# A change to a kernel

A Trainium2 kernel in raw Bass. Each change is traced through the code before it is run; then its result is given, and at the end why.

## The inputs

From the reference program:

~~~python
kernel_name = 'mk_gnn_resnorm_d1_gnn_r8_ec00a8'
~~~

The reference program's inputs, by name, type and shape:

~~~text
x: float32 [6250, 128]
src: int32 [200000]
dst: int32 [200000]
edge_attr_128: float32 [200000, 128]
L0_gnn_Wq: float32 [8, 128, 16]
L0_gnn_Wk: float32 [8, 128, 16]
L0_gnn_Wv: float32 [8, 128, 16]
L0_gnn_Wke: float32 [8, 128, 16]
L0_gnn_Wve: float32 [8, 128, 16]
L0_gnn_gq: float32 [8, 16]
L0_gnn_bq: float32 [8, 16]
L0_gnn_gk: float32 [8, 16]
L0_gnn_bk: float32 [8, 16]
L0_gnn_gv: float32 [8, 16]
L0_gnn_bv: float32 [8, 16]
L0_gnn_gke: float32 [8, 16]
L0_gnn_bke: float32 [8, 16]
L0_gnn_gve: float32 [8, 16]
L0_gnn_bve: float32 [8, 16]
L0_gnn_relk_W: float32 [32, 16]
L0_gnn_relk_b: float32 [16]
L0_gnn_relk_g: float32 [16]
L0_gnn_relk_beta: float32 [16]
L0_gnn_relv_W: float32 [32, 16]
L0_gnn_relv_b: float32 [16]
L0_gnn_relv_g: float32 [16]
L0_gnn_relv_beta: float32 [16]
L0_gnn_z_W: float32 [16, 16]
L0_gnn_z_b: float32 [16]
L0_gnn_z_g: float32 [16]
L0_gnn_z_beta: float32 [16]
~~~

## The kernel

This version passes the check below. Parts that the changes do not touch are left out, as marked.

~~~python
import numpy as np
import concourse.bass as bass
from concourse import mybir
from contextlib import ExitStack
P = 128
N, E, F, H, D = 6250, 200000, 128, 8, 16
C = D - 1
HC = H * C
TILES = 4
GE = TILES * P
GROUPS = -(-E // GE)
KT = -(-E // (P * P))
ROWS = KT * P
# ... lines 14 to 16 left out
BLOCKS = -(-N // P)
NODES = BLOCKS * P
LAST = N - (BLOCKS - 1) * P
EPS = 1e-5
AW = 2 * F
CHUNKS = P // H
CT = -(-(-(-E // P)) // CHUNKS)
# ... lines 24 to 30 stand in the diff
QROWS = N + P
BATCH = 3
BE = BATCH * GE
# ... lines 34 to 39 stand in the diff
def edge_attention(nc, a, out):
    f32, bf16, i32, u32 = mybir.dt.float32, mybir.dt.bfloat16, mybir.dt.int32, mybir.dt.uint32
    ctx = ExitStack()
    with ctx:
        def sb(name, shape, dt=f32):
            return ctx.enter_context(nc.sbuf_tensor(name, shape, dt))
        def dram(name, shape, dt=f32):
            return nc.dram_tensor(name, shape, dt, kind="Internal").ap()
        table = dram("node_table", [N, 2 * HC])
        q_rank = dram("q_by_rank", [QROWS, 3 * F], bf16)
        sums_d = dram("tile_sums", [SUM_ROWS, AW])
        qk_d = dram("edge_qk", [H, PLACES])
        fresh_d = dram("edge_fresh", [PLACES], bf16)
        lse_d = dram("edge_lse", [CE, P])
        feat_d = dram("rank_features", [3, ROWS * P], bf16)
        chain_d = dram("tile_chains", [ROWS])
        carry_d = dram("tile_carries", [ROWS], i32)
        rank_d = dram("tile_ranks", [ROWS], i32)
        rowtab_d = dram("tile_dst", [ROWS, P + 1])
        banks = ctx.enter_context(nc.psum_tensor("banks", [P, 8, 512], f32))
        bank = [banks[:, i, :] for i in range(8)]
        ident = sb("ident", [P, P])
        eps_c = sb("eps_c", [P, 1])
# ... lines 63 to 71 left out
        sum_idx = sb("sum_idx", [P, BLOCKS], i32)
        carry_idx = sb("carry_idx", [P, KT], i32)
        mid = ctx.enter_context(ExitStack())
        def sb_mid(name, shape, dt=f32):
            return mid.enter_context(nc.sbuf_tensor(name, shape, dt))
        w_node = sb_mid("w_node", [P, NW])
        w_edge = sb_mid("w_edge", [P, 4 * HC])
        table_bias = sb_mid("table_bias", [P, 2 * HC])
# ... lines 80 to 95 stand in the diff
    def __init__(self, nc):
        self.nc, self.scope, self.sems = nc, ExitStack(), []
    def sb(self, name, shape, dt=mybir.dt.float32):
        return self.scope.enter_context(self.nc.sbuf_tensor(name, shape, dt))
# ... lines 100 to 109 stand in the diff
    banks, bank, ident, table = t["banks"], t["bank"], t["ident"], t["table"]
    ph = Phase(nc)
    sb, sem = ph.sb, ph.sem
    PAIRS = BLOCKS // 2
    NP = PAIRS + 1
# ... lines 115 to 127 stand in the diff
    w_c = sb("w_c", [P, 5, F])
    w_ct = sb("w_ct", [P, 5, F])
# ... lines 130 to 133 left out
    small = sb("small", [P, 4 + D])
# ... lines 135 to 155 left out
    b_rep = sb("b_rep", [D, H, C])
    src_i = sb("src_i", [P, KT, P], i32)
# ... lines 158 to 169 stand in the diff
    corner = sb("corner", [1, P])
    sent = sb("sent", [P, 2])
    lastx = sb("lastx", [P, KT + 2])
    firstx = sb("firstx", [P, KT + 2])
# ... lines 174 to 180 stand in the diff
    prev_i = sb("prev_i", [P, KT], i32)
    prev_f = sb("prev_f", [P, KT])
    dump_i = sb("dump_i", [P, KT], i32)
    rank_o = sb("rank_o", [P, KT], i32)
    base = sb("base", [P, KT])
    key_i = sb("key_i", [P, 2, KT], i32)
    key_f = sb("key_f", [P, 4, KT])
    key_o = sb("key_o", [P, KT], i32)
    e16_i = sb("e16_i", [CHUNKS, 2], i32)
    e16 = sb("e16", [CHUNKS, 2])
    room_a = sb("room_a", [P, BLOCKS * (P + 1)])
# ... lines 192 to 206 stand in the diff
    lb_next = sb("lb_next", [P, BLOCKS])
# ... lines 208 to 229 left out
    s_lead, s_pool, s_pool2 = sem("pads_ready"), sem("pool_consts"), sem("pool_masks")
    s_w, s_sm, s_dst, s_src, s_e16 = sem("weights_loaded"), sem("small_loaded"), sem("dst_loaded"), sem("src_loaded"), sem("chunk_ends_loaded")
    s_chain = sem("dve_chain")
    s_rank, s_rl, s_lf, s_shift, s_diff, s_ge = (sem("ranks_ready"), sem("last_ranks"), sem("tile_ends"), sem("tile_ends_shifted"),
# ... lines 234 to 237 left out
    s_hit = [sem(f"tile_dst_gathered{i}") for i in range(SETS)]
    s_cnt, s_lb, s_lbn, s_here, s_pre, s_idx = (sem("edges_counted"), sem("first_edges_ready"), sem("next_edges"), sem("nodes_present"),
                                                sem("present_summed"), sem("rank_rows_ready"))
    s_nrow, s_nf = sem("rank_code_rows"), sem("rank_code_loaded")
# ... lines 242 to 248 stand in the diff
    s_srcf, s_srct, s_srcc = sem("src_floats"), sem("src_transposed"), sem("src_copied")
# ... lines 250 to 252 left out
    s_xt, s_xc, s_pr, s_sq, s_var, s_ln, s_r = (sem("nodes_xT"), sem("nodes_xT_copied"), sem("nodes_projected"),
# ... lines 254 to 260 stand in the diff
    x_ps = banks[:, 6, :]
    shift_ps, car_ps, e16_ps = bank[2][:, 0:KT + 3], bank[2][:, 3 * P:3 * P + 2], bank[2][:, 3 * P + 8:3 * P + 10]
    locT_ps = bank[2][0:1, P:3 * P]
    rel_ps, col_ps = bank[0][:, 0:4 * C + 4 + D], bank[0][:, P:P + 10]
# ... lines 265 to 277 stand in the diff
            rest = E - whole
            parts = lambda ap, lo, hi: ap[lo * ROWS:hi * ROWS].rearrange("(p e) -> p e", e=ROWS)
# ... lines 280 to 303 left out
            sp.dma_start(t["rowtab_d"].rearrange("(p k) e -> p (k e)", k=KT), flat(dst_x[:])).then_inc(s_rt, 16)
            sp.wait_ge(s_nrow, 5)
            sp.wait_ge(s_pool2, 1)
            for i in range(5):
                sp.dma_start(t["nfeat"][i:i + 1, :], nrow_b[:, i, :]).then_inc(s_nf, 16)
            for c in range(NP + 3):
# ... lines 310 to 316 left out
                if c == FEAT_AT + 2:
# ... lines 318 to 321 left out
                    sp.dma_start(t["feat_d"][:, whole:E].rearrange("i (o e) -> o i e", o=1),
                                 feat[KF_P:KF_P + 1].rearrange("p i k e -> p i (k e)")[:, :, 0:rest]).then_inc(s_st, 16)
                    sp.dma_start(t["feat_d"][:, E:E + FEAT_PAD].rearrange("i (o e) -> o i e", o=1), feat_pad[:]).then_inc(s_st, 16)
                if c == FRESH_AT + 1:
                    sp.wait_ge(s_fresh, 2)
                    sp.dma_start(t["fresh_d"][0:whole].rearrange("(p e) -> p e", e=ROWS), flat(flag_b[0:KF_P])).then_inc(s_st, 16)
                    sp.dma_start(t["fresh_d"][whole:E].rearrange("(o e) -> o e", o=1), flat(flag_b[KF_P:KF_P + 1])[:, 0:rest]).then_inc(s_st, 16)
                    sp.dma_start(t["fresh_d"][E:PLACES].rearrange("(o e) -> o e", o=1), flag_pad[:]).then_inc(s_st, 16)
                if c == KEY_AT + 1:
# ... lines 331 to 333 left out
                    sp.dma_start(t["chain_d"].rearrange("(p k) -> p k", k=KT), tq[:, 1, :]).then_inc(s_st, 16)
# ... lines 335 to 337 left out
                if c == ZEROS_AT:
                    sp.wait_ge(s_pool2, MASKS + 4)
                    sp.dma_start(t["q_rank"][N:N + P, :], zero_q[:]).then_inc(s_st, 16)
                    sp.dma_start(t["sums_d"][ZERO_ROW:SUM_ROWS, :].rearrange("(k p) c -> p k c", p=P), zero_s[:].unsqueeze(1).to_broadcast([P, 1 + KT, AW])).then_inc(s_st, 16)
                n = c - 3
                if pair(n):
                    b, nb, rows = pair(n)
                    sp.wait_ge(s_tb, n + 1)
                    sp.dma_start(table[P * b:P * b + nb * rows, :].rearrange("(b p) f -> p b f", p=rows), tb[0:rows, n % 3, 0:nb, :]).then_inc(s_tst[n % 3], 16)
# ... lines 347 to 351 left out
            sp.wait_ge(s_st, 16 * 9)
        @block.gpsimd
        def _(pool):
            g = nc.gpsimd
# ... lines 356 to 361 stand in the diff
            g.memset(ident[:], 0.0).then_inc(s_pool, 1)
# ... lines 363 to 370 stand in the diff
            g.memset(t["ones_row"][:], 1.0).then_inc(s_pool, 1)
# ... lines 372 to 377 stand in the diff
            g.memset(nrow_b[:, 1:3, :], -1.0).then_inc(s_pool, 1)
            g.memset(flag_pad[:], -BIG).then_inc(s_pool, 1)
# ... lines 380 to 398 stand in the diff
            g.affine_select(out=tri[:], in_=tri[:], compare_op=ALU.is_gt, fill=0.0, base=0,
                            pattern=[[1, P]], channel_multiplier=-1).then_inc(s_pool2, 1)
            g.iota(dump_i[:], pattern=[[1, KT]], base=ZERO_ROW + P, channel_multiplier=KT).then_inc(s_pool2, 1)
            g.memset(zero_q[:], 0.0).then_inc(s_pool2, 1)
            g.memset(zero_s[:], 0.0).then_inc(s_pool2, 1)
            last_tile = pool.alloc_register("last_tile")
            tiles_less_2 = pool.to_reg(ROWS - 2)
            pool.reg_add(last_tile, tiles_less_2, 1)
            for i, (b0, b1) in enumerate(PICKS):
# ... lines 408 to 410 left out
                for b in range(b0, b1):
# ... lines 412 to 417 stand in the diff
            pool.wait_ge(s_idx, 1)
            for n in range(NP):
# ... lines 420 to 423 left out
                for b2 in range(b, b + nb):
                    g.indirect_dma_start(out=t["q_rank"], out_offset=bass.IndirectOffsetOnAxis(ap=row_idx[0:rows, b2:b2 + 1].bitcast(u32), axis=0),
# ... lines 426 to 430 left out
        def _(dve):
            v = nc.vector
            done = [0]
            def link(ins):
                done[0] += 1
                ins.then_inc(s_chain, 1)
                dve.wait_ge(s_chain, done[0])
            flat = lambda ap: ap.rearrange("p k e -> p (k e)")
            v.memset(dst_i[96:P], FAR).then_inc(s_lead, 1)
# ... lines 440 to 442 left out
            v.tensor_copy(out=lastx[:, 2:KT + 2], in_=dst_i[:, :, P - 1]).then_inc(s_lf, 1)
            v.tensor_copy(out=firstx[:, 1:KT + 1], in_=dst_i[:, :, 0]).then_inc(s_lf, 1)
            dve.wait_ge(s_pool, 3)
            link(v.tensor_tensor(out=flag[:, :, 1:P], in0=dst_i[:, :, 1:P], in1=dst_i[:, :, 0:P - 1], op=ALU.not_equal))
            v.tensor_tensor_scan(out=flat(rank[:]), data0=flat(keep[:]), data1=flat(flag[:]), initial=0.0,
# ... lines 448 to 452 left out
            link(v.tensor_scalar(out=w_mean[:], in0=w_mean[:], scalar1=1.0 / D, scalar2=None, op0=ALU.mult))
# ... lines 454 to 467 stand in the diff
            link(v.tensor_tensor(out=tqx[:], in0=firstx[:], in1=lastx[:], op=ALU.is_equal))
# ... lines 469 to 472 left out
            link(v.scalar_tensor_tensor(out=tq[:, 4, :], in0=rlx[:, 0:KT], scalar=1.0, in1=linked, op0=ALU.add, op1=ALU.subtract))
# ... lines 474 to 480 left out
            dve.wait_ge(s_pool2, MASKS + 2)
# ... lines 482 to 491 left out
            link(v.tensor_copy(out=n_f[:], in_=n_i[:]))
# ... lines 493 to 497 left out
            v.tensor_tensor_scan(out=car_row[:, 1, 1:P + 1], data0=tot_row[:, 1, :], data1=tot_row[:, 1, :], initial=0.0, op0=ALU.max, op1=ALU.max).then_inc(s_row, 1)
# ... lines 499 to 508 stand in the diff
            v.tensor_copy(out=dst_x[:, :, P], in_=key_f[:, 0, :]).then_inc(s_fr, 1)
            v.tensor_copy(out=rank_o[:], in_=key_f[:, 0, :]).then_inc(s_ro, 1)
            link(v.tensor_scalar(out=base[:], in0=loc[:, 1, :], scalar1=car_ps[:, 1:2], scalar2=None, op0=ALU.max))
# ... lines 512 to 514 left out
            link(v.tensor_tensor(out=bdb[:], in0=m15, in1=basis[:].unsqueeze(1).to_broadcast([P, H, C]), op=ALU.mult))
# ... lines 516 to 534 left out
            v.tensor_tensor(out=zbd[:], in0=mask[:], in1=small[:, 4:4 + D].unsqueeze(1).to_broadcast([P, H, D]), op=ALU.mult).then_inc(s_mat, 1)
            tiles_of(1)
            tiles_of(2)
            dve.wait_ge(s_t, len(PICKS))
# ... lines 539 to 668 left out
        def _(act):
# ... lines 670 to 678 left out
            act.dma_start(rel_in[:, 2:4, :], a["relv_W"].rearrange("(t d) e -> e t d", t=2)).then_inc(s_sm, 16)
            for i, name in enumerate(("relk_b", "relv_b")):
# ... lines 681 to 692 stand in the diff
            act.wait_ge(s_rank, 1)
            sc_.activation(feat[:, 0, :, :], rank[:], ACT.Copy).then_inc(s_f0, 1)
            act.wait_ge(s_srct, 1)
            by_part = t["cols"][:].rearrange("e (p k) -> e k p", k=KT)
# ... lines 697 to 707 left out
            sc_.activation(by_head(t["table_bias"][:]), halves(bank[6][:, 2 * HC:4 * HC]), ACT.Copy).then_inc(s_wev, 1)
            sc_.activation(t["q_bias"][:], bank[2][:, P:2 * P], ACT.Copy).then_inc(s_wev, 1)
            sc_.activation(t["zfold"][:], bank[2][:, 2 * P:3 * P], ACT.Copy).then_inc(s_wev, 1)
            sc_.activation(by_head(t["w_edge"][:, 0:2 * HC]), halves(bank[7][:, 0:2 * HC]), ACT.Copy).then_inc(s_wev, 1)
            sc_.activation(by_head(t["w_edge"][:, 2 * HC:4 * HC]), halves(bank[7][:, 2 * HC:4 * HC]), ACT.Copy).then_inc(s_wev, 1)
            for c in range(NP + 5):
                n = c - 2
                if pair(n):
# ... lines 716 to 719 left out
                    sc_.activation(lnv[0:rows, 0:nb, :], var[0:rows, 0:nb, :], ACT.Ln, bias=t["eps_c"][0:rows, 0:1], scale=1.0 / D).then_inc(s_ln, 1)
# ... lines 721 to 745 left out
                if pair(n):
                    b, nb, rows = pair(n)
                    act.wait_ge(s_q, n + 1)
                    if n == 0:
                        act.wait_ge(s_t, len(PICKS))
                    sc_.activation(qp[0:rows, b:b + nb, 0:F], q[0:rows, n % 3, 0:nb, :], ACT.Copy).then_inc(s_1, 1)
                if c == FEAT_AT:
                    act.wait_ge(s_sqr, 1)
                    sc_.activation(feat[:, 1, :, :], sq_rank, ACT.Copy).then_inc(s_f1, 1)
# ... lines 755 to 761 stand in the diff
            nc.tensor.matmul(shift_ps[:, KT + 2:KT + 3], identx[:, 2:P + 2], firstx[:, 1:2], start=True, stop=True)
            pe.wait_ge(s_rl, 1)
            nc.tensor.matmul(shift_ps[:, KT + 1:KT + 2], identx[:, 0:P], rlx[:, KT:KT + 1], start=True, stop=True).then_inc(s_shift, 1)
            pe.wait_ge(s_wc, 1)
            for i in range(5):
                at = bank[0][:, i * F:(i + 1) * F] if i < 4 else bank[1][:, 0:F]
                last = nc.tensor.transpose(at, w_c[:, i, :], ident[:])
# ... lines 769 to 775 left out
            def pick(i):
                b0, b1 = PICKS[i]
# ... lines 778 to 780 left out
            pe.wait_ge(s_diff, 1)
# ... lines 782 to 785 left out
            nc.tensor.transpose(locT_ps[:, P:2 * P], loc[:, 1, KT - 1:KT], ident[:]).then_inc(s_locT, 1)
            pe.wait_ge(s_relt, 1)
            pe.wait_ge(s_sm, 16 * SMALLS)
            nc.tensor.transpose(col_ps, col_in[:], ident[0:10, 0:10]).then_inc(s_colT, 1)
# ... lines 790 to 819 left out
            pe.wait_ge(s_t, len(PICKS))
            pe.wait_ge(s_wev, 10)
            for c in range(NP + 1):
# ... lines 823 to 835 left out
                if pair(n):
# ... lines 837 to 840 left out
                    for c2 in range(nb):
                        last = nc.tensor.transpose(x_ps[:, c2 * F:c2 * F + rows], xb[0:rows, n % XR, c2, :], ident[0:rows, 0:rows])
                    last.then_inc(s_xt, 1)
                if c == LB_AT:
                    pe.wait_ge(s_lb, 1)
                    pe.wait_ge(s_pool2, MASKS + 1)
                    nc.tensor.matmul(lbn_ps, identx[:, 2:P + 2], lb[:, 0:BLOCKS], start=True, stop=False)
                    nc.tensor.matmul(lbn_ps, corner[:], lb[0:1, 1:BLOCKS + 1], start=False, stop=True).then_inc(s_lbn, 1)
# ... lines 849 to 866 stand in the diff
    yln = sb("e_yln", [P, TILES, 2 * H])
    yr = sb("e_yr", [P, 2, TILES, 2 * H])
    rows = sb("e_rows", [P, RR, TILES, 2 * HC])
    p = sb("e_p", [P, PR, TILES, H, 2, D])
    z = sb("e_z", [P, ZR, TILES, 3 * H, D])
# ... lines 872 to 883 left out
    s_ea = [sem(f"ea_loaded{i}") for i in range(EA)]
    s_ft = [sem(f"features_cols_loaded{i}") for i in range(FB)]
    s_q = [sem(f"q_loaded{i}") for i in range(QR)]
    s_ga = [sem(f"gathered{i}") for i in range(RR)]
    s_sst = [sem(f"sums_stored{i}") for i in range(AG)]
# ... lines 889 to 893 left out
    s_qx, s_pq, s_z, s_zl, s_zr = sem("q_expanded"), sem("pq_ready"), sem("z_summed"), sem("z_ln"), sem("z_rstd")
# ... lines 895 to 901 stand in the diff
        turns = (GROUPS - 1 - PEEL) // UNROLL
# ... lines 903 to 907 left out
    def use(x, i, ring):
        return (UNROLL // ring) * i + (x // ring + 1)
    def batch(x, i):
# ... lines 911 to 921 stand in the diff
            r_w = [sp.alloc_register(f"sp_first_rank{j}") for j in range(TILES)]
            def body(c, i, loop):
                if is_group(c, loop):
                    n, k = UNROLL * i + c, c % EA
                    if loop or c >= EA:
                        sp.wait_ge(s_tr, n - EA + 1)
                    if loop or c < GROUPS - 1:
                        sp.dma_start(ea[:, k, :, :],
                                     a["edge_attr_128"][bass.ds(GE * n, GE), :].rearrange("(j p) f -> p j f", p=P)).then_inc(s_ea[k], 16)
# ... lines 931 to 935 left out
                    if c % BATCH == 0:
                        b, kb = batch(c, i), (c // BATCH) % FB
                        if loop or c >= BATCH * FB:
                            used = c - BATCH * (FB - 1)
                            if loop:
                                sp.reg_alu(r_used, n, BATCH * (FB - 1), ALU.subtract)
# ... lines 942 to 951 stand in the diff
                    sp.reg_load(r_w, t["rank_i"][0:1, bass.ds(TILES * n, TILES)])
                    first = [sp.snap(r_w[j], min_val=0, max_val=N) for j in range(TILES)]
                    if loop or x >= QR:
                        sp.wait_ge(s_qx, n - QR + 1)
                    for j in range(TILES):
                        sp.dma_start(qw[:, k, j, :], t["q_rank"][bass.ds(first[j], P), :]).then_inc(s_q[k], 16)
# ... lines 958 to 963 left out
                if is_batch_end(x, loop):
                    b, kb, ng = batch(x, i), (x // BATCH) % 2, groups_in(x, loop)
                    sp.wait_ge(s_qktc, b + 1)
                    sp.dma_start(t["qk_d"][:, bass.ds(BE * b, GE * ng)].rearrange("h (t e) -> t h e", e=P), qkt[0:H * TILES * ng, kb, :]).then_inc(s_qst[kb], 16)
            every(sp, body, GROUPS + STORE_LAG)
            for k in range(AG):
                sp.wait_ge(s_sst[k], 16 * len(range(k, GROUPS, AG)))
# ... lines 971 to 973 left out
        def _(pe):
# ... lines 975 to 992 left out
            def body(c, i, loop):
                x = c - 4
                if is_group(x, loop):
                    n, kb = UNROLL * i + x, (x // BATCH) % FB
# ... lines 997 to 1003 left out
                    nc.tensor.matmul(misc, t["nfeat"][:], feat[:, kb, (x % BATCH) * GE:(x % BATCH + 1) * GE], start=True, stop=True).then_inc(s_ohtp, 1)
# ... lines 1005 to 1021 left out
                if is_group(x, loop):
                    n, k, kb = UNROLL * i + x, x % QR, (x // BATCH) % FB
# ... lines 1024 to 1028 left out
                        last = nc.tensor.matmul(misc[:, j * P:(j + 1) * P], feat[:, kb, at:at + P], t["nfeat"][:], start=True, stop=True)
# ... lines 1030 to 1057 left out
        def _(act):
# ... lines 1059 to 1065 left out
            def body(c, i, loop):
# ... lines 1067 to 1133 left out
                if is_batch_end(x, loop):
                    b, kb, ng = batch(x, i), (x // BATCH) % 2, groups_in(x, loop)
                    act.wait_ge(s_qkt, b + 1)
                    if loop or x // BATCH >= 2:
                        act.wait_ge(s_qst[kb], 16 * (2 * i + (x // BATCH) // 2))
                    nc.scalar.activation(qkt[0:H * TILES * ng, kb, :], misc[0:H * TILES * ng, 0:P], ACT.Copy).then_inc(s_qktc, 1)
            every(act, body, GROUPS + 9)
        @block.gpsimd
        def _(pool):
# ... lines 1143 to 1145 left out
            def body(c, i, loop):
                x = c - 3
                if is_group(x, loop):
                    n, k, kb = UNROLL * i + x, x % RR, (x // BATCH) % FB
                    pool.wait_ge(s_ft[kb], 32 * (i + (x // BATCH) // FB + 1))
                    if loop or x >= RR:
                        pool.wait_ge(s_pt, n - RR + 1)
                    pool.reg_add(last_node, nodes_less_2, 1)
                    for j in range(TILES):
                        at = (x % BATCH) * TILES + j
                        g.indirect_dma_start(out=rows[:, k, j, :], out_offset=None, in_=table,
                                             in_offset=bass.IndirectOffsetOnAxis(ap=gcol[:, kb, at:at + 1].bitcast(u32), axis=0),
                                             bounds_check=last_node, oob_is_err=True).then_inc(s_ga[k], 16)
            every(pool, body, GROUPS + 3)
# ... lines 1160 to 1166 stand in the diff
            def body(c, i, loop):
                x = c - 5
                if is_group(x, loop):
                    n, k = UNROLL * i + x, x % PR
                    dve.wait_ge(s_ga[x % RR], 64 * use(x, i, RR))
                    dve.wait_ge(s_p, n + 1)
                    v.tensor_tensor(out=p[:, k, :, :, :, 0:C].rearrange("p t h k c -> p (t h k) c"), in0=p[:, k, :, :, :, 0:C].rearrange("p t h k c -> p (t h k) c"),
                                    in1=rows[:, x % RR, :, :].rearrange("p t (h c) -> p (t h) c", c=C), op=ALU.add).then_inc(s_pt, 1)
# ... lines 1175 to 1182 left out
                if is_group(x, loop):
# ... lines 1184 to 1186 left out
                    if loop or x >= ZR:
                        dve.wait_ge(s_z, n - ZR + 1)
                        dve.wait_ge(s_qk, n - ZR + 1)
# ... lines 1190 to 1192 left out
                if is_group(x, loop):
                    n = UNROLL * i + x
                    dve.wait_ge(s_qk0, n + 1)
                    if loop or x >= HR:
                        dve.wait_ge(s_agg, 2 * (n - HR) + 2)
                        dve.wait_ge(s_qkt, batch(x - HR, i) + 1)
                    v.tensor_tensor(out=hh[:, x % HR, :, :, 1, C], in0=qk0[:], in1=z[:, x % ZR, :, 2 * H:3 * H, C], op=ALU.add).then_inc(s_qk, 1)
# ... lines 1200 to 1209 left out
                if is_group(x, loop):
# ... lines 1211 to 1215 left out
                    v.tensor_tensor(out=zw[:, x % 2, :, :, 1], in0=hh[:, x % HR, :, :, 1, C], in1=zw[:, x % 2, :, :, 0], op=ALU.mult).then_inc(s_w2, 1)
                x = c - 4
                if is_group(x, loop):
# ... lines 1219 to 1221 left out
                    if loop or x >= PR:
                        dve.wait_ge(s_h, n - PR + 1)
                        dve.wait_ge(s_psq, n - PR + 1)
# ... lines 1225 to 1229 left out
                if is_group(x, loop):
                    n, k = UNROLL * i + x, x % PR
                    dve.wait_ge(s_w2, n + 1)
                    v.tensor_tensor(out=hh[:, x % HR, :, :, :, 0:C].rearrange("p t h s c -> p (t h) s c"),
                                    in0=p[:, k, :, :, 1, 0:C].rearrange("p t h c -> p (t h) c").unsqueeze(2).to_broadcast([P, TILES * H, 2, C]),
                                    in1=zw[:, x % 2, :, :, :].rearrange("p t h s -> p (t h) s").unsqueeze(3).to_broadcast([P, TILES * H, 2, C]),
                                    op=ALU.mult).then_inc(s_h, 1)
                x = c - 2
                if is_group(x, loop):
                    n = UNROLL * i + x
                    dve.wait_ge(s_ysq, n + 1)
                    if loop or x >= 2:
# ... lines 1242 to 1248 stand in the diff
    ident, rows16, banks, bank = t["ident"], t["rows16"], t["banks"], t["bank"]
# ... lines 1250 to 1254 left out
    RS, LR = 4, 2
    PARTS = [(0, 1), (1, 4), (4, 9), (9, NSUB)]
    UNITS, HALF = 2 * KT, KT * P
    SETS = -(-UNITS // 4)
    NBK, EARLY = 4, 4
# ... lines 1260 to 1263 left out
    ph = Phase(nc)
    sb, sem = ph.sb, ph.sem
# ... lines 1266 to 1282 left out
    ge = ratio[:, RS - 1, 0:BLOCKS * (CHUNKS + 1)].rearrange("p (b c) -> p b c", c=CHUNKS + 1)
# ... lines 1284 to 1306 left out
    ring = lambda n: [blocks4(room(NBK * P)) for _ in range(n)]
# ... lines 1308 to 1310 left out
    small = lambda: room(NBK * H).rearrange("p (b h) -> p b h", h=H)
# ... lines 1312 to 1336 left out
    def turn(n):
        if not 0 <= n < TURNS:
            return None
# ... lines 1340 to 1346 stand in the diff
            g.memset(low, -BIG).then_inc(s_pre, 1)
            g.memset(firsts[:, KT - 1, :], 0.0).then_inc(s_k2, 1)
            g.iota(thr_i[:], pattern=[[CE, CHUNKS + 1]], base=0, channel_multiplier=0).then_inc(s_k, 1)
            g.iota(p_i[:, 0:1], pattern=[[0, 1]], base=0, channel_multiplier=1).then_inc(s_k, 1)
            g.iota(c_i[:], pattern=[[0, CB], [1, CHUNKS]], base=0, channel_multiplier=0).then_inc(s_k, 1)
            g.iota(b_i[:], pattern=[[1, CB], [0, H]], base=0, channel_multiplier=0).then_inc(s_k, 1)
# ... lines 1353 to 1419 left out
        def _(dve):
            v = nc.vector
            done = [0]
            def link(ins):
                done[0] += 1
                ins.then_inc(s_ch, 1)
                dve.wait_ge(s_ch, done[0])
            of = lambda ap: ap.rearrange("o (h c) -> o h c", h=H)
# ... lines 1428 to 1803 left out
        def _(pe):
# ... lines 1805 to 1872 left out
            for c in range(TURNS + 4):
# ... lines 1874 to 1891 left out
                if turn(n):
# ... lines 1893 to 1897 left out
                    for b in range(nb):
# ... lines 1899 to 1905 stand in the diff
    import concourse.bacc as _bacc
# ... lines 1907 to 1919 left out
~~~

## The check

Each version is built for the chip and then run in the instruction-level simulator with its race detector on. The run must end, and the outputs must be finite and agree with the reference within bounds. A version can fail by a data race, a semaphore race, a deadlock, NaN or inf, wrong values, a read of memory that it has not written, or a refusal by the build. The simulator fills memory that was never written with NaN and refuses most reads of bytes that still belong to an earlier tile.

## Change 1, to the kernel above

~~~diff
--- before.py
+++ after.py
@@ -24,7 +24,7 @@
 CE = CT * P
 PLACES = CHUNKS * CE
 BIG = 1.0e30
-FAR = 1000000
+FAR = 8000
 OUT_RANK = 256.0
 ZERO_ROW = GROUPS * GE
 SUM_ROWS = ZERO_ROW + P + ROWS
@@ -34,6 +34,8 @@
 BATCHES = -(-GROUPS // BATCH)
 FEAT_PAD = BATCHES * BE - E
 NW = 3 * HC + F + 2 * HC
+FB = 4
+ONES = 0x3F803F80
 UNROLL = 12
 PEEL = 24
 STORE_LAG = 12
@@ -80,16 +82,17 @@
         q_bias = sb_mid("q_bias", [P, F])
         cols = sb_mid("cols", [P, ROWS], i32)
         rank_i = sb_mid("first_rank", [1, ROWS], i32)
-        nfeat = sb_mid("rank_code", [5, P], bf16)
-        start(nc, a, dict(table=table, q_rank=q_rank, sums_d=sums_d, feat_d=feat_d, rowtab_d=rowtab_d, fresh_d=fresh_d, chain_d=chain_d,
+        nfeat = sb_mid("rank_code", [P, P], bf16)
+        feat = sb_mid("e_feat", [P, FB, BE], bf16)
+        sems = start(nc, a, dict(table=table, q_rank=q_rank, sums_d=sums_d, feat_d=feat_d, rowtab_d=rowtab_d, fresh_d=fresh_d, chain_d=chain_d,
                           carry_d=carry_d, rank_d=rank_d, banks=banks, bank=bank, ident=ident, eps_c=eps_c, one_c=one_c, rows16=rows16,
                           zfold=zfold, zb_row=zb_row, beta_row=beta_row, ones_row=ones_row, ends_f=ends_f, end_pos=end_pos,
                           first_pos=first_pos, sum_idx=sum_idx, carry_idx=carry_idx, w_node=w_node, w_edge=w_edge,
-                          table_bias=table_bias, q_bias=q_bias, cols=cols, rank_i=rank_i, nfeat=nfeat))
-        edges(nc, a, dict(table=table, q_rank=q_rank, sums_d=sums_d, qk_d=qk_d, feat_d=feat_d, banks=banks, ident=ident,
-                          w_edge=w_edge, cols=cols, rank_i=rank_i, nfeat=nfeat, eps_c=eps_c))
+                          table_bias=table_bias, q_bias=q_bias, cols=cols, rank_i=rank_i, nfeat=nfeat, feat=feat))
+        sems = edges(nc, a, dict(sems=sems, table=table, q_rank=q_rank, sums_d=sums_d, qk_d=qk_d, feat_d=feat_d, banks=banks, ident=ident,
+                          w_edge=w_edge, cols=cols, rank_i=rank_i, nfeat=nfeat, feat=feat, eps_c=eps_c))
         mid.close()
-        tail(nc, a, dict(qk_d=qk_d, fresh_d=fresh_d, lse_d=lse_d, sums_d=sums_d, chain_d=chain_d, banks=banks, bank=bank, ident=ident,
+        tail(nc, a, dict(sems=sems, qk_d=qk_d, fresh_d=fresh_d, lse_d=lse_d, sums_d=sums_d, chain_d=chain_d, banks=banks, bank=bank, ident=ident,
                          one_c=one_c, eps_c=eps_c, ends_f=ends_f, carry_idx=carry_idx, zfold=zfold, zb_row=zb_row, beta_row=beta_row,
                          ones_row=ones_row, rows16=rows16, end_pos=end_pos, first_pos=first_pos, sum_idx=sum_idx), out)
 class Phase:
@@ -100,10 +103,10 @@
     def sem(self, name):
         self.sems.append(self.nc.alloc_semaphore(name=name))
         return self.sems[-1]
-    def close(self):
+    def close(self, clear):
         self.scope.close()
-        self.nc.clear_and_free_semaphores(self.sems)
-        self.nc.all_engine_barrier()
+        if clear:
+            self.nc.clear_and_free_semaphores(clear)
 def start(nc, a, t):
     f32, bf16, i32, u32 = mybir.dt.float32, mybir.dt.bfloat16, mybir.dt.int32, mybir.dt.uint32
     ALU, ACT, AX = mybir.AluOpType, mybir.ActivationFunctionType, mybir.AxisListType
@@ -115,13 +118,13 @@
     assert BLOCKS % 2 == 1
     SLOTS = 4
     SETS = -(-BLOCKS // SLOTS)
-    PICKS = [(0, 12), (12, 36), (36, BLOCKS)]
+    PICKS = [(0, 16), (16, 34), (34, BLOCKS)]
     XR = 4
-    SET_AT = {5 * k // 4 + 2: k for k in range(SETS)}
-    LB_AT = 5 * (SETS - 1) // 4 + 3
-    FEAT_AT, FRESH_AT, KEY_AT = 3, 5, 7
+    SET_AT = {9 * k // 8: k for k in range(SETS)}
+    LB_AT = 9 * (SETS - 1) // 8 + 1
+    FEAT_AT, FRESH_AT, KEY_AT = 16, 18, 20
     RANK_AT = 1
-    ZEROS_AT = 9
+    ZEROS_AT = 15
     assert LB_AT < NP
     w_all = sb("w_all", [P, 5, F])
     w_mean = sb("w_mean", [P, 5 * H])
@@ -158,12 +161,12 @@
     src_f = src_i[:].bitcast(f32)
     dst_i = sb("dst_i", [P, KT, P], i32)
     dst_x = sb("dst_x", [P, KT, P + 1])
-    flag = sb("flag", [P, KT, P])
-    keep = sb("keep", [P, KT, P])
+    flag = sb("flag", [P, KT, P], bf16)
+    keep = sb("keep", [P, KT, P], bf16)
     rank = sb("rank", [P, KT, P])
     sq_rank = dst_i[:].bitcast(f32)
     feat = sb("feat", [P, 3, KT, P], bf16)
-    flag_b = keep[:].rearrange("p k e -> p (k e)")[:, 0:ROWS // 2].bitcast(bf16).rearrange("p (k e) -> p k e", e=P)
+    flag_b = keep
     flag_pad = sb("flag_pad", [1, PLACES - E], bf16)
     feat_pad = sb("feat_pad", [1, 3, FEAT_PAD], bf16)
     identx = sb("identx", [P, P + 2])
@@ -174,7 +177,8 @@
     rlx = sb("rlx", [P, KT + 1])
     tqx = sb("tqx", [P, KT + 2])
     tq = sb("tq", [P, 8, KT])
-    diff = sb("diff", [P, KT + 1])
+    step = sb("step", [P, KT])
+    diff = sb("diff", [P, 2 * KT + 1], bf16)
     loc = sb("loc", [P, 2, KT])
     tot_row = sb("tot_row", [1, 2, P])
     car_row = sb("car_row", [1, 2, P + 1])
@@ -192,15 +196,16 @@
     room_b = sb("room_b", [P, BLOCKS * 3 * F // 2])
     n_row_i = room_a[:, 0:NODES].bitcast(i32)
     hits = room_a[:].rearrange("p (b c) -> p b c", c=P + 1)
-    ge = room_b[:, 0:NODES]
+    ge = room_b[:].bitcast(bf16)[:, 0:NODES]
     qp = room_b[:].bitcast(bf16).rearrange("p (b f) -> p b f", f=3 * F)
     n_i = sb("n_i", [P, BLOCKS], i32)
     n_f = sb("n_f", [P, BLOCKS])
-    cmp_t = sb("cmp_t", [P, BLOCKS, KT])
+    cmp_room = sb("cmp_room", [P, BLOCKS * KT])
+    cmp_t = cmp_room[:].rearrange("p (b k) -> p b k", k=KT)
     t_f = sb("t_f", [P, BLOCKS])
     t_i = sb("t_i", [P, BLOCKS], i32)
     j_i = sb("j_i", [P, BLOCKS], i32)
-    cmp4 = sb("cmp4", [P, SLOTS, P])
+    cmp4 = cmp_room[:, 0:SLOTS * P].rearrange("p (b e) -> p b e", e=P)
     cnt = sb("cnt", [P, BLOCKS])
     w_of = sb("w_of", [P, BLOCKS])
     lb = t["first_pos"]
@@ -242,7 +247,7 @@
     s_f0, s_sqr, s_f1, s_f2, s_fresh = (sem("feature_rank"), sem("rank_squared"), sem("feature_high"), sem("feature_low"), sem("flags_ready"))
     s_ro, s_rst, s_ri, s_key, s_kst, s_ki = (sem("first_ranks_int"), sem("first_ranks_stored"), sem("first_ranks_loaded"), sem("keys_ready"),
                                              sem("keys_stored"), sem("keys_loaded"))
-    s_st = sem("tables_stored")
+    s_st, s_ring = sem("tables_stored"), sem("feature_ring_set")
     s_wc, s_wt, s_wtc = sem("weights_centred"), sem("weights_transposed"), sem("weights_T_copied")
     s_colT, s_col, s_e16f = sem("columns_T"), sem("columns_copied"), sem("chunk_ends_float")
     s_relt, s_rel, s_mat, s_prod, s_wev = (sem("rel_T_ready"), sem("rel_in_basis"), sem("matrices_ready"), sem("products"), sem("weights_ready"))
@@ -254,7 +259,7 @@
                                                 sem("nodes_squared"), sem("nodes_var"), sem("nodes_ln"), sem("nodes_rstd"))
     s_u, s_tb, s_qs, s_q = sem("nodes_scaled"), sem("nodes_table"), sem("nodes_q_scaled"), sem("nodes_q")
     s_1, s_r1, s_2, s_3 = sem("nodes_part1"), sem("nodes_rest1"), sem("nodes_part2"), sem("nodes_part3")
-    CONSTS, MASKS = 25 + C, 9
+    EDGES, CONSTS, MASKS = 13, 27 + C, 8
     SMALLS = 5 + 2 + 2 + 10 + 3
     first = [banks[:, 3 * k:3 * k + 2, :] for k in range(2)]
     second = [banks[:, 3 * k + 2, :] for k in range(2)]
@@ -265,13 +270,13 @@
     src_ps = [bank[5], bank[6], bank[7], bank[1][:, P:2 * P]]
     lbn_ps, pre_ps = bank[7][:, 0:BLOCKS], bank[7][:, P:P + 2 * BLOCKS]
     def picked(b0, b1):
-        w = KT + 1
+        w = 2 * KT + 1
         return bank[3 + PICKS.index((b0, b1)) % 2][:, 0:(b1 - b0) * w].rearrange("p (b c) -> p b c", c=w)
     def pair(n):
         if not 0 <= n < NP:
             return None
         return (2 * n, 2, P) if n < PAIRS else (BLOCKS - 1, 1, LAST)
-    with nc.allow_non_contiguous_dma(reason="small weight and index layouts"), nc.Block() as block:
+    with nc.allow_non_contiguous_dma(reason="small weight and index layouts"), nc.Block(no_gpsimd_drain=True) as block:
         @block.sync
         def _(sp):
             whole = KF_P * ROWS
@@ -356,6 +361,7 @@
             g.memset(flag[:, :, 0:1], 0.0).then_inc(s_pool, 1)
             g.memset(keep[:, :, 0:1], 0.0).then_inc(s_pool, 1)
             g.memset(keep[:, :, 1:P], 1.0).then_inc(s_pool, 1)
+            g.iota(n_row_i, pattern=[[1, NODES]], base=0, channel_multiplier=0).then_inc(s_pool, 1)
             g.iota(d_i[:, 0:1], pattern=[[0, 1]], base=0, channel_multiplier=1).then_inc(s_pool, 1)
             g.iota(c_i[:], pattern=[[1, C]], base=0, channel_multiplier=0).then_inc(s_pool, 1)
             g.memset(identx[:], 0.0).then_inc(s_pool, 1)
@@ -363,8 +369,16 @@
             g.memset(sent[:], 0.0).then_inc(s_pool, 1)
             g.memset(mask[:], 1.0).then_inc(s_pool, 1)
             g.memset(t["one_c"][:], 1.0).then_inc(s_pool, 1)
-            g.memset(diff[:, KT:KT + 1], float(KT)).then_inc(s_pool, 1)
+            g.memset(diff[:, 2 * KT:2 * KT + 1], float(KT)).then_inc(s_pool, 1)
             g.memset(car_row[:, :, 0:1], 0.0).then_inc(s_pool, 1)
+            pool.wait_ge(s_pool, EDGES)
+            g.affine_select(out=identx[:], in_=identx[:], compare_op=ALU.not_equal, fill=1.0, base=1,
+                            pattern=[[-1, P + 2]], channel_multiplier=1).then_inc(s_pool2, 1)
+            g.affine_select(out=ident[:], in_=ident[:], compare_op=ALU.not_equal, fill=1.0, base=0,
+                            pattern=[[-1, P]], channel_multiplier=1).then_inc(s_pool2, 1)
+            g.affine_select(out=sent[:], in_=sent[:], compare_op=ALU.not_equal, fill=-1.0, base=0,
+                            pattern=[[1 - P, 2]], channel_multiplier=1).then_inc(s_pool2, 1)
+            g.memset(diff[0:1, 2 * KT:2 * KT + 1], 0.0).then_inc(s_pool2, 1)
             for c in range(C):
                 g.memset(scale_v[:, c:c + 1], float(1.0 / np.sqrt((c + 1.0) * (c + 2.0)))).then_inc(s_pool, 1)
             g.memset(t["eps_c"][:], EPS).then_inc(s_pool, 1)
@@ -372,6 +386,7 @@
             g.memset(tri[:], 1.0).then_inc(s_pool, 1)
             g.memset(ones[:], 1.0).then_inc(s_pool, 1)
             g.memset(zeros_b[:], 0.0).then_inc(s_pool, 1)
+            g.memset(t["nfeat"][:], 0.0).then_inc(s_pool, 1)
             g.memset(corner[:, 0:P - 1], 0.0).then_inc(s_pool, 1)
             g.memset(corner[:, P - 1:P], 1.0).then_inc(s_pool, 1)
             g.memset(lb[:, BLOCKS:BLOCKS + 1], float(E)).then_inc(s_pool, 1)
@@ -380,19 +395,11 @@
             g.memset(feat_pad[:, 0, :], OUT_RANK).then_inc(s_pool, 1)
             g.memset(feat_pad[:, 1, :], OUT_RANK * OUT_RANK).then_inc(s_pool, 1)
             g.memset(feat_pad[:, 2, :], 0.0).then_inc(s_pool, 1)
-            pool.wait_ge(s_pool, CONSTS)
-            g.affine_select(out=identx[:], in_=identx[:], compare_op=ALU.not_equal, fill=1.0, base=1,
-                            pattern=[[-1, P + 2]], channel_multiplier=1).then_inc(s_pool2, 1)
-            g.affine_select(out=ident[:], in_=ident[:], compare_op=ALU.not_equal, fill=1.0, base=0,
-                            pattern=[[-1, P]], channel_multiplier=1).then_inc(s_pool2, 1)
-            g.affine_select(out=sent[:], in_=sent[:], compare_op=ALU.not_equal, fill=-1.0, base=0,
-                            pattern=[[1 - P, 2]], channel_multiplier=1).then_inc(s_pool2, 1)
-            g.memset(diff[0:1, KT:KT + 1], 0.0).then_inc(s_pool2, 1)
             g.affine_select(out=mask[:], in_=mask[:], compare_op=ALU.is_ge, fill=0.0, base=0,
                             pattern=[[-D, H], [0, D]], channel_multiplier=1).then_inc(s_pool2, 1)
-            g.iota(n_row_i, pattern=[[1, NODES]], base=0, channel_multiplier=0).then_inc(s_pool2, 1)
             g.iota(n_i[:], pattern=[[P, BLOCKS]], base=0, channel_multiplier=1).then_inc(s_pool2, 1)
             g.iota(prev_i[:], pattern=[[P, KT]], base=-P, channel_multiplier=P * KT).then_inc(s_pool2, 1)
+            pool.wait_ge(s_pool, CONSTS)
             pool.wait_ge(s_pool2, 5)
             g.affine_select(out=mask[:], in_=mask[:], compare_op=ALU.is_ge, fill=0.0, base=D - 1,
                             pattern=[[D, H], [0, D]], channel_multiplier=-1).then_inc(s_pool2, 1)
@@ -412,6 +419,11 @@
                     g.indirect_dma_start(out=hits[:, b, :], out_offset=None, in_=t["rowtab_d"],
                                          in_offset=bass.IndirectOffsetOnAxis(ap=t_i[:, b:b + 1].bitcast(u32), axis=0),
                                          bounds_check=last_tile, oob_is_err=True).then_inc(s_hit[b // SLOTS], 16)
+            ring = t["feat"][:].rearrange("p k e -> p (k e)").bitcast(i32)
+            g.memset(ring, 0).then_inc(s_ring, 1)
+            pool.wait_ge(s_ring, 1)
+            g.memset(ring[0:5, :], ONES).then_inc(s_ring, 1)
+            pool.wait_ge(s_ring, 2)
             last_row = pool.alloc_register("last_q_row")
             rows_less_2 = pool.to_reg(N - 2)
             pool.reg_add(last_row, rows_less_2, 1)
@@ -454,14 +466,17 @@
             v.tensor_tensor(out=w_c[:].rearrange("p i (h d) -> p (i h) d", d=D),
                             in0=w_all[:].rearrange("p i (h d) -> p (i h) d", d=D),
                             in1=w_mean[:].unsqueeze(2).to_broadcast([P, 5 * H, D]), op=ALU.subtract).then_inc(s_wc, 1)
-            dve.wait_ge(s_pool2, 8)
+            dve.wait_ge(s_pool2, 4)
             dve.wait_ge(s_shift, 1)
             link(v.tensor_scalar(out=lastx[:, 0:2], in0=shift_ps[:, KT - 2:KT], scalar1=sent[:, 0:1], scalar2=None, op0=ALU.add))
-            v.tensor_tensor(out=diff[:, 0:KT], in0=lastx[:, 2:KT + 2], in1=shift_ps[:, 0:KT], op=ALU.subtract).then_inc(s_diff, 1)
+            link(v.tensor_tensor(out=step[:], in0=lastx[:, 2:KT + 2], in1=shift_ps[:, 0:KT], op=ALU.subtract))
+            link(v.tensor_copy(out=diff[:, 0:KT], in_=step[:]))
+            v.tensor_tensor(out=diff[:, KT:2 * KT], in0=step[:], in1=diff[:, 0:KT], op=ALU.subtract).then_inc(s_diff, 1)
             v.tensor_scalar(out=ge, in0=n_row_i, scalar1=lastx[:, 1:2], scalar2=None, op0=ALU.is_gt).then_inc(s_ge, 1)
             link(v.tensor_scalar(out=firstx[:, 0:1], in0=shift_ps[:, KT:KT + 1], scalar1=sent[:, 0:1], scalar2=None, op0=ALU.add))
             link(v.tensor_scalar(out=firstx[:, KT + 1:KT + 2], in0=shift_ps[:, KT + 2:KT + 3], scalar1=sent[:, 1:2], scalar2=None, op0=ALU.add))
             link(v.tensor_scalar(out=rlx[:, 0:1], in0=shift_ps[:, KT + 1:KT + 2], scalar1=sent[:, 0:1], scalar2=None, op0=ALU.add))
+            dve.wait_ge(s_pool2, MASKS - 1)
             link(v.tensor_copy(out=prev_f[:], in_=prev_i[:]))
             link(v.tensor_copy(out=n128[0:1, :], in_=n_row_i[0:1, 0:P]))
             linked, before, after = tqx[:, 1:KT + 1], tqx[:, 0:KT], tqx[:, 2:KT + 2]
@@ -499,10 +514,11 @@
             def tiles_of(i):
                 b0, b1 = PICKS[i]
                 dve.wait_ge(s_pick, i + 1)
-                link(v.tensor_tensor(out=cmp_t[:, b0:b1, :], in0=picked(b0, b1)[:, :, 0:KT],
-                                     in1=n_f[:, b0:b1].unsqueeze(2).to_broadcast([P, b1 - b0, KT]), op=ALU.is_lt))
+                link(v.tensor_tensor(out=cmp_t[:, b0:b1, :], in0=n_f[:, b0:b1].unsqueeze(2).to_broadcast([P, b1 - b0, KT]),
+                                     in1=picked(b0, b1)[:, :, 0:KT], op=ALU.subtract))
+                link(v.tensor_tensor(out=cmp_t[:, b0:b1, :], in0=cmp_t[:, b0:b1, :], in1=picked(b0, b1)[:, :, KT:2 * KT], op=ALU.is_gt))
                 link(v.tensor_reduce(out=t_f[:, b0:b1], in_=cmp_t[:, b0:b1, :], axis=AX.X, op=ALU.add))
-                link(v.tensor_tensor(out=t_f[:, b0:b1], in0=t_f[:, b0:b1], in1=picked(b0, b1)[:, :, KT], op=ALU.add))
+                link(v.tensor_tensor(out=t_f[:, b0:b1], in0=t_f[:, b0:b1], in1=picked(b0, b1)[:, :, 2 * KT], op=ALU.add))
                 v.tensor_copy(out=t_i[:, b0:b1], in_=t_f[:, b0:b1]).then_inc(s_t, 1)
             dve.wait_ge(s_car, 1)
             link(v.tensor_scalar(out=key_f[:, 0, :], in0=loc[:, 0, :], scalar1=car_ps[:, 0:1], scalar2=None, op0=ALU.add))
@@ -681,12 +697,12 @@
                 act.dma_start(rb_in[:, i:i + 1], a[name].rearrange("(d o) -> d o", o=1)).then_inc(s_sm, 16)
             for i, name in enumerate(("z_b", "z_g", "z_beta")):
                 act.dma_start(t["rows16"][:, i, :], a[name].partition_broadcast(P)).then_inc(s_sm, 16)
+            sc_ = nc.scalar
+            sc_.preload_act_table_set("natural_log_exp_and_others")
             act.wait_ge(s_dst, 16 * 3)
-            sc_ = nc.scalar
             sc_.activation(dst_x[:, :, 0:P], dst_i[:], ACT.Copy).then_inc(s_dstx, 1)
             act.wait_ge(s_src, 16 * 3)
             sc_.activation(src_f, src_i[:], ACT.Copy).then_inc(s_srcf, 1)
-            nc.scalar.preload_act_table_set("natural_log_exp_and_others")
             act.wait_ge(s_wt, 1)
             sc_.activation(w_ct[:, 0:4, :].rearrange("p i n -> p (i n)"), bank[0], ACT.Copy).then_inc(s_wtc, 1)
             sc_.activation(w_ct[:, 4, :], bank[1][:, 0:F], ACT.Copy).then_inc(s_wtc, 1)
@@ -755,7 +771,7 @@
         @block.tensor
         def _(pe):
             flat2 = lambda ap: ap.rearrange("p h c -> p (h c)")
-            pe.wait_ge(s_pool2, 8)
+            pe.wait_ge(s_pool2, 4)
             pe.wait_ge(s_lf, 2)
             nc.tensor.matmul(shift_ps[:, 0:KT], identx[:, 0:P], lastx[:, 2:KT + 2], start=True, stop=True)
             nc.tensor.matmul(shift_ps[:, KT:KT + 1], identx[:, 0:P], firstx[:, KT:KT + 1], start=True, stop=True)
@@ -849,18 +865,19 @@
                     pe.wait_ge(s_here, 1)
                     nc.tensor.matmul(pre_ps[:, 0:BLOCKS], tri[:], here[:], start=True, stop=True)
                     nc.tensor.matmul(pre_ps[:, BLOCKS:2 * BLOCKS], ones[:], here[:], start=True, stop=True).then_inc(s_pre, 1)
-    ph.close()
+    ph.close([])
+    return ph.sems
 def edges(nc, a, t):
     f32, bf16, i32, u32 = mybir.dt.float32, mybir.dt.bfloat16, mybir.dt.int32, mybir.dt.uint32
     ALU, ACT, AX = mybir.AluOpType, mybir.ActivationFunctionType, mybir.AxisListType
     table, banks, ident = t["table"], t["banks"], t["ident"]
     ph = Phase(nc)
     sb, sem = ph.sb, ph.sem
-    EA, QR, RR, PR, HR, OR, AG, FB, ZR = 4, 6, 3, 6, 6, 6, 4, 4, 3
+    EA, QR, RR, PR, HR, OR, AG, ZR = 4, 6, 3, 6, 6, 6, 4, 3
     ea = sb("e_ea", [P, EA, TILES, F])
     eat = sb("e_eat", [P, 4, GE])
     qw = sb("e_q", [P, QR, TILES, 3 * F], bf16)
-    feat = sb("e_feat", [5, FB, BE], bf16)
+    feat = t["feat"]
     gcol = sb("e_gcol", [P, FB, BATCH * TILES], i32)
     ysq = sb("e_ysq", [P, 2, TILES, 2 * HC])
     yvar = sb("e_yvar", [P, 2, TILES, 2 * H])
@@ -895,7 +912,7 @@
     s_qk0, s_qk, s_w2, s_h, s_zw = sem("qk_dot"), sem("qk_ready"), sem("w2_ready"), sem("h_ready"), sem("z_weight")
     s_agg, s_ags = sem("summed_to_ranks"), sem("sums_copied")
     s_qkt, s_qktc, s_init = sem("qk_transposed"), sem("qkt_copied"), sem("edges_init")
-    INIT = 3
+    INIT = 2
     def every(eng, body, last):
         for c in range(PEEL):
             body(c, 0, False)
@@ -911,11 +928,12 @@
         return (UNROLL // BATCH) * i + x // BATCH
     def is_group(x, loop):
         return loop or 0 <= x < GROUPS
+    nc.clear_and_free_semaphores(t["sems"])
     def is_batch_end(x, loop):
         return is_group(x, loop) and (x % BATCH == BATCH - 1 or (not loop and x == GROUPS - 1))
     def groups_in(x, loop):
         return BATCH if loop or x % BATCH == BATCH - 1 else x % BATCH + 1
-    with nc.Block() as block:
+    with nc.Block(no_gpsimd_drain=True) as block:
         @block.sync
         def _(sp):
             r_used = sp.alloc_register("sp_used")
@@ -942,10 +960,8 @@
                                 used = r_used
                             sp.wait_ge(s_ohp, used)
                             sp.wait_ge(s_pt, used)
+                        sp.dma_start(feat[0:3, kb, :], t["feat_d"][:, bass.ds(BE * b, BE)]).then_inc(s_ft[kb], 16)
                         sp.dma_start(gcol[:, kb, :], t["cols"][:, bass.ds(BATCH * TILES * b, BATCH * TILES)]).then_inc(s_ft[kb], 16)
-                        if not loop and c == 0:
-                            sp.wait_ge(s_init, INIT)
-                        sp.dma_start(feat[0:3, kb, :], t["feat_d"][:, bass.ds(BE * b, BE)]).then_inc(s_ft[kb], 16)
                 x = c - 1
                 if is_group(x, loop):
                     n, k = UNROLL * i + x, x % QR
@@ -1160,7 +1176,6 @@
         @block.vector
         def _(dve):
             v = nc.vector
-            v.memset(feat[:], 1.0).then_inc(s_init, 1)
             v.memset(p[:, :, :, :, :, C:D], 1.0).then_inc(s_init, 1)
             v.memset(hh[:, :, :, :, 0, C:D], 1.0).then_inc(s_init, 1)
             dve.wait_ge(s_init, INIT)
@@ -1242,7 +1257,8 @@
                         dve.wait_ge(s_yl, n - 1)
                     v.tensor_reduce(out=yvar[:, x % 2, :, :], in_=ysq[:, x % 2, :, :].rearrange("p t (h c) -> p t h c", c=C), axis=AX.X, op=ALU.add).then_inc(s_yv, 1)
             every(dve, body, GROUPS + 8)
-    ph.close()
+    ph.close([])
+    return ph.sems
 def tail(nc, a, t, out):
     f32, bf16, i32, u32 = mybir.dt.float32, mybir.dt.bfloat16, mybir.dt.int32, mybir.dt.uint32
     ALU, ACT, AX = mybir.AluOpType, mybir.ActivationFunctionType, mybir.AxisListType
@@ -1340,7 +1356,7 @@
         whole = n < TURNS - 1 or BLOCKS % NBK == 0 and LAST == P
         return (NBK, P) if whole else (BLOCKS - NBK * n, LAST)
     xb_bank = (bank[3], bank[7])
-    with nc.allow_non_contiguous_dma(reason="rows of 512 bytes"), nc.Block() as block:
+    with nc.allow_non_contiguous_dma(reason="rows of 512 bytes"), nc.Block(no_gpsimd_drain=True) as block:
         @block.gpsimd
         def _(pool):
             g = nc.gpsimd
@@ -1899,7 +1915,7 @@
                         nc.tensor.matmul(xb_bank[n % 2][rr, b * F:(b + 1) * F], ident[rr, rr], xb[n % 3][rr, b, :], start=True, stop=False)
                         last = nc.tensor.matmul(xb_bank[n % 2][rr, b * F:(b + 1) * F], t["ones_row"][:, rr], t["beta_row"][:], start=False, stop=True)
                     last.then_inc(s["xb_ps"], 1)
-    ph.close()
+    ph.close(t["sems"] + ph.sems)
 _WEIGHTS = ["Wq", "Wk", "Wv", "Wke", "Wve", "gq", "bq", "gk", "bk", "gv", "bv", "gke", "bke", "gve", "bve",
             "relk_W", "relk_b", "relk_g", "relk_beta", "relv_W", "relv_b", "relv_g", "relv_beta", "z_W", "z_b", "z_g", "z_beta"]
 def kernel(**inputs):
~~~

### Trace

**Step 1, hunks in order.**
- FAR goes from 1000000 to 8000. FB and ONES become module constants.
- nfeat grows to [P, P]. feat moves to `mid` as [P, FB, BE] bf16. start and edges return their semaphores.
- `close(clear)` loses its barrier and clears only on request.
- PICKS, SET_AT, LB_AT, FEAT_AT, FRESH_AT, KEY_AT and ZEROS_AT change.
- flag and keep become bf16, and `flag_b = keep`.
- step is new, and diff becomes bf16 with 2*KT+1 columns.
- ge becomes bf16 inside room_b. cmp_t and cmp4 share cmp_room.
- s_ring is new. EDGES=13, CONSTS=27+C, MASKS=8. `picked` has width 2*KT+1 in banks 3 and 4. Blocks use no_gpsimd_drain.
- The Pool constants are reordered, and ring memsets are added.
- DVE waits 4, then MASKS-1. tiles_of compares against two columns. The ACT table preload moves earlier, and PE waits 4.
- edges: the clear comes after allocation, INIT is 2, the SP wait and DVE's feat memset are gone, and the two loads swap. tail clears edges' and its own semaphores.

**Step 2, Pool counts.** Before `pool.wait_ge(s_pool, EDGES)` the increments are: flag 1, keep 2 and 3, n_row_i 4, d_i 5, c_i 6, identx 7, ident 8, sent 9, mask 10, one_c 11, diff 12, car_row 13. That equals EDGES. CONSTS gains two (n_row_i and nfeat), from 25+C to 27+C. s_pool2 runs: identx 1, ident 2, sent 3, diff row 0 4, mask 5, n_i 6, prev_i 7, second mask 8. MASKS=8 agrees, and `pool.wait_ge(s_pool2, 5)` still names the first mask select. tri follows the CONSTS wait as number 9, dump_i is 10, zero_s is 12 = MASKS+4. `dve.wait_ge(s_pool, 3)` still covers flag and both keep memsets.

**Step 3, does a wait of 4 cover what is read next?** PE uses identx and ident, numbers 1 and 2. DVE reads sent (3) and n_row_i, whose increment preceded the EDGES wait. PE reads diff column 26 after s_diff, and DVE raised that after seeing 4, which includes the row-0 memset. prev_i is number 7, and `dve.wait_ge(s_pool2, MASKS - 1)` is exactly 7. All are covered.

**Step 4, constants that were covered by the old wait of 8.** scale_v, eps_c, ones_row, nrow_b and nfeat are now written after EDGES. s_pool2 at 7 comes later on the same Pool queue, and each Q7 core takes instructions in order, so completion of number 7 implies theirs. DVE's printed `dve.wait_ge(s_pool2, MASKS + 2)` goes further, past Pool's CONSTS wait.
SP's nfeat load waits `s_pool2, 1`, which does not prove the nfeat memset. It also waits `s_nrow, 5`. The writers of those rows are left out. n128, a natural source for them, is written after the wait of 7. If the rows follow it, the memset is ordered. This remains a point resting on unseen lines.

**Step 5, exactness of the split.** dst values are at most 6249, and the padding is 8000. A step is below 8192, where bf16 spacing is at most 32, so the residual is at most 16 and exact. With FAR at 1000000 this would not hold. 8000 also stays above NODES=6272, so padding matches no node. ge is 0 or 1, both matmul operands are bf16, and PSUM sums integers exactly in fp32. `n_f - hi > lo` equals `hi + lo < n`. Each DVE instruction takes one PSUM tensor, as the Trainium skill's PSUM page requires.

**Step 6, widths and banks.** KT=13, so w=27. The picks hold 16, 18 and 15 blocks: 432, 486 and 405 columns, all under 512. Banks are 3, 4, 3. The third pick's wait for tiles_of(0) is among left-out lines that the diff does not touch. Column 2*KT holds 13, or 0 in row 0, and is added to t_f as before.

**Step 7, aliases.** cmp_room has 637 floats and cmp4 takes 512. cmp4 serves the gathered sets, after tiles_of(2), whose reduction of cmp_t is linked. ge lies under qp, and the first qp write waits `s_t, len(PICKS)`. hits overwrites n_row_i only after the tile picks, which follow both the ge and n128 reads in DVE order. flag_b has keep's shape and dtype, and SP's slices form the same 3-D pattern. Its DVE writer is left out.

**Step 8, schedule indices.** SETS=13. 9*k//8 gives 0,1,2,3,4,5,6,7,9,10,11,12,13, all distinct. LB_AT=14, one past the last set, as 18 was one past 17. NP=25. SP's loop has 28 trips, so its actions at 18, 19, 21 and 15 all run and s_st still reaches nine stores. c=0 needs set 0, whose gather depends on s_t and the rowtab store, both before the DVE loop and before SP's node loop. No new cycle shows.

**Step 9, the feat ring.** `g.memset(ring, 0)` is completed by `s_ring, 1` before rows 0:5 receive ONES, and `s_ring, 2` closes the second. 0x3F803F80 spans bits 29 to 7, 23 significant bits, so a pass through fp32 is exact too; it reads as two bf16 ones. edges loads rows 0:3, leaving 3 and 4 at one and 5:128 at zero. nfeat rows 5:128 are zero, so K=128 matmuls add zero, with no NaN. Shapes are [128,128] by [128,128], and [128,128] by [128,512]. s_ft still gets 32 per batch, and DVE's two remaining init memsets match INIT=2. SP's removed wait guarded the removed memset, and the ring writes ended in the previous block.

**Step 10, can the clears race?** start's semaphores are cleared after edges has allocated its own, so edges cannot hold a freed number. Their waits lie in the closed start block. tail may reuse them, but edges' block end lies between. edges' semaphores stay live through tail and are cleared last. This rests on Block's end ordering the engines without the Pool drain. Pool's final scatter wait (lines 426-430) is left out; edges' final gathers are awaited by DVE on s_ga. The Trainium skill does not describe that option.

**Step 11, space.** The start phase gains 12288 bytes for feat. It gives back 6656 from flag and keep and 2048 from cmp4, a net of about 3.6 KB. The printed tensors sum to roughly 172 KB against about 208 KB. The whole cannot be formed.

**Step 12, weighing.** No certain fault emerges. The riskiest new access is SP's first load into feat rows 0:3 without a semaphore, closed by `pool.wait_ge(s_ring, 2)` and the end of start's block. Next come the nfeat memset against its load, then space. The forecast is a pass, with a data race as the main alternative.

Verdict before the run: it passes the check (chance of passing: 73 in 100).

### Result

The version passed the check. It also gave the right result on a Trainium2 chip.

## Why change 1 passed

A near version failed with a semaphore race:

~~~text
SemaphoreRace: SP (I-2224) increments semaphore 100:ea_loaded0 from 0 to 16 but is not ordered after Pool (I-2220), which cleared it: on hardware the increment may land before that and be discarded.
~~~

From that version to this one:

~~~diff
--- before.py
+++ after.py
@@ -85,10 +85,10 @@
         nfeat = sb_mid("rank_code", [P, P], bf16)
         feat = sb_mid("e_feat", [P, FB, BE], bf16)
-        start(nc, a, dict(table=table, q_rank=q_rank, sums_d=sums_d, feat_d=feat_d, rowtab_d=rowtab_d, fresh_d=fresh_d, chain_d=chain_d,
+        sems = start(nc, a, dict(table=table, q_rank=q_rank, sums_d=sums_d, feat_d=feat_d, rowtab_d=rowtab_d, fresh_d=fresh_d, chain_d=chain_d,
                           carry_d=carry_d, rank_d=rank_d, banks=banks, bank=bank, ident=ident, eps_c=eps_c, one_c=one_c, rows16=rows16,
                           zfold=zfold, zb_row=zb_row, beta_row=beta_row, ones_row=ones_row, ends_f=ends_f, end_pos=end_pos,
                           first_pos=first_pos, sum_idx=sum_idx, carry_idx=carry_idx, w_node=w_node, w_edge=w_edge,
                           table_bias=table_bias, q_bias=q_bias, cols=cols, rank_i=rank_i, nfeat=nfeat, feat=feat))
-        sems = edges(nc, a, dict(table=table, q_rank=q_rank, sums_d=sums_d, qk_d=qk_d, feat_d=feat_d, banks=banks, ident=ident,
+        sems = edges(nc, a, dict(sems=sems, table=table, q_rank=q_rank, sums_d=sums_d, qk_d=qk_d, feat_d=feat_d, banks=banks, ident=ident,
                           w_edge=w_edge, cols=cols, rank_i=rank_i, nfeat=nfeat, feat=feat, eps_c=eps_c))
         mid.close()
@@ -866,5 +866,6 @@
                     nc.tensor.matmul(pre_ps[:, 0:BLOCKS], tri[:], here[:], start=True, stop=True)
                     nc.tensor.matmul(pre_ps[:, BLOCKS:2 * BLOCKS], ones[:], here[:], start=True, stop=True).then_inc(s_pre, 1)
-    ph.close(ph.sems)
+    ph.close([])
+    return ph.sems
 def edges(nc, a, t):
     f32, bf16, i32, u32 = mybir.dt.float32, mybir.dt.bfloat16, mybir.dt.int32, mybir.dt.uint32
@@ -928,4 +929,5 @@
     def is_group(x, loop):
         return loop or 0 <= x < GROUPS
+    nc.clear_and_free_semaphores(t["sems"])
     def is_batch_end(x, loop):
         return is_group(x, loop) and (x % BATCH == BATCH - 1 or (not loop and x == GROUPS - 1))
~~~

The easiest break was the semaphore handover from start to edges. `close` no longer ends in `self.nc.all_engine_barrier()`, so nothing printed orders another engine after Pool's clear. The near version called `ph.close(ph.sems)` at the end of start, which cleared and freed the numbers. edges then allocated them again. Its message shows Pool (I-2220) clearing semaphore 100 and SP (I-2224) raising it as `ea_loaded0` from 0 to 16 with no order between them. The increment is likely the first `ea` load's `.then_inc(s_ea[k], 16)`. The message gives the rule: an increment not ordered after the clear may land before it and be discarded.

Here start ends with `ph.close([])` and `return ph.sems`. `nc.clear_and_free_semaphores(t["sems"])` stands in edges after its `sem(...)` calls. start's numbers are still held then, so edges gets others, and the clear touches nothing that edges raises or awaits. tail can take the freed numbers only after edges' block has ended, and edges' own numbers are cleared in tail's last line.

In the kernel before the change, the barrier inside `close` protected the same reuse. Both runs agree with this reading. That a block's end orders the engines is builder behaviour that no printed line shows.

The trace in hindsight. The forecast was right. Step 10 decided it: "edges cannot hold a freed number". Step 12 ranked the feat load first and did not list this handover among its risks. A false number: step 11, "roughly 172 KB"; the printed start-phase tensors add up to about 165,000 bytes, and several are left out. The counts EDGES 13, CONSTS 27+C, MASKS 8, and the widths 432, 486 and 405 recount correctly. The pass settles for this build the nfeat doubt of step 4, the space doubt and the missing Pool drain. Steps 4, 6, 7 and 10 leaned partly on left-out lines; step 10 also assumed that a block's end orders the engines.

To carry over. When a barrier after a semaphore clear is removed, check that no number being cleared can be allocated again and incremented by another engine before something orders that engine after the clear. Allocating the next phase's semaphores before freeing the old ones gives this between neighbouring phases.
